# A change to a kernel

A Trainium2 kernel in Tile for eight cores. Each change is traced through the code before it is run; then its result is given, and at the end why.

## The inputs

From the reference program:

~~~python
kernel_name = 'mk_prb_d1_jaxref_r8_c0c512'
~~~

The reference program's inputs, by name, type and shape, before any split over the cores:

~~~text
L0_attn_hidden_states: bfloat16 [2, 512, 512]
L0_attn_qkv_w: bfloat16 [12288, 512]
L0_attn_out_w: bfloat16 [512, 4096]
L0_attn_gate_w: bfloat16 [4096, 512]
L0_attn_norm_w: bfloat16 [4096]
L0_ffn_W_base: bfloat16 [512, 512]
L0_ffn_b_base: bfloat16 [512]
L0_ffn_W_router: bfloat16 [8, 512]
L0_ffn_A: bfloat16 [8, 16, 512]
L0_ffn_B: bfloat16 [8, 512, 16]
~~~

## The kernel

This version passes the check below.

~~~python
import ml_dtypes
import numpy as np
from contextlib import ExitStack
import concourse.bass as bass
from concourse import mybir
F32 = mybir.dt.float32
BF16 = mybir.dt.bfloat16
AF = mybir.ActivationFunctionType
ALU = mybir.AluOpType
GROUPS = [list(range(8))]
ALL = ("core_a", "core_b", "hbm")
PIECES = [
    (0, (0, 1, 2, 3), 0, 512),
    (1, (0,), 0, 512),
    (1, (1,), 0, 512),
    (1, (2,), 0, 512),
    (1, (3,), 0, 256),
    (1, (3,), 256, 512),
]
ZP = [(0, (0, 1, 2, 3)), (1, (0, 1))]
def input_shard_spec():
    return {
        "L0_attn_qkv_w": (ALL, None),
        "L0_attn_gate_w": (ALL, None),
        "L0_attn_out_w": (None, ALL),
        "L0_attn_norm_w": (ALL,),
    }
def _slopes():
    h = np.arange(32, dtype=np.float64) + 1.0
    base = 1.0 / 2.0 ** (8.0 / 32)
    factor = 1.0 - 1 / (31 + 1e-05) + 1e-05
    return (base**h) * factor
def _tables():
    sl = _slopes().reshape(8, 1, 4, 1)
    t = np.arange(128)
    d = (t[None, :] - t[:, None])[None, :, None, :]
    dm = (np.exp(-sl * np.maximum(d, 0)) * (d >= 0)).reshape(8, 128, 512)
    qd = np.broadcast_to(np.exp(-sl * (t + 1.0)), (8, 128, 4, 128)).reshape(8, 128, 512)
    kd = np.exp(-sl[..., 0] * (127.0 - t)[None, :, None])
    kl = np.concatenate([kd, np.broadcast_to(np.exp(-sl[..., 0] * 128.0), (8, 128, 4))], axis=2)
    hi = kl.astype(ml_dtypes.bfloat16)
    lo = kl - hi.astype(np.float64)
    return np.concatenate([dm, qd, hi.astype(np.float64), lo], axis=2).astype(ml_dtypes.bfloat16)
def kernel(tc, ins, outs):
    nc = tc.nc
    x = ins["L0_attn_hidden_states"]
    qkv_w, gate_w = ins["L0_attn_qkv_w"], ins["L0_attn_gate_w"]
    out_w, norm_w = ins["L0_attn_out_w"], ins["L0_attn_norm_w"]
    W_base, b_base = ins["L0_ffn_W_base"], ins["L0_ffn_b_base"]
    W_router, A, B = ins["L0_ffn_W_router"], ins["L0_ffn_A"], ins["L0_ffn_B"]
    out = outs[0]
    table_dram = nc.inline_tensor(_tables(), name="table")
    rp = np.arange(128) % 16
    sel_np = np.zeros((128, 4, 128), ml_dtypes.bfloat16)
    for j in range(4):
        sel_np[np.arange(128), j, 64 + 16 * j + rp] = 1.0
    selx_np = np.zeros((128, 4, 128), ml_dtypes.bfloat16)
    for c in range(4):
        selx_np[np.arange(128), c, 16 * c + rp] = 1.0
        selx_np[np.arange(128), c, 64 + 16 * c + rp] = 1.0
    sel_np = np.concatenate([sel_np[:, 0:2], selx_np], axis=1)
    sel_dram = nc.inline_tensor(sel_np.reshape(128, 768), name="selmat")
    with ExitStack() as ctx:
        cst = ctx.enter_context(tc.tile_pool(name="cst", bufs=1))
        wk = ctx.enter_context(tc.tile_pool(name="wk", bufs=2))
        ps = ctx.enter_context(
            tc.tile_pool(name="ps", bufs=2, space=bass.MemoryType.PSUM)
        )
        ctx.enter_context(tc.manual_schedule())
        BUFS = {"proj": 3, "sc": 2, "at": 2, "misc": 1}
        def psum(shape, dt, tag, name):
            return ps.tile(shape, dt, name=name, tag=tag, bufs=BUFS[tag])
        xt = [cst.tile([128, 512], BF16, name=f"xt{i}") for i in range(4)]
        xt2 = [cst.tile([128, 2, 512], BF16, name=f"xu{i}") for i in range(2)]
        W = cst.tile([128, 4, 4, 384], BF16, name="W")
        gT = cst.tile([128, 4, 512], BF16, name="gT")
        owT = cst.tile([128, 4, 512], BF16, name="owT")
        wbT = cst.tile([128, 4, 512], BF16, name="wbT")
        AT = cst.tile([128, 4, 144], BF16, name="AT")
        TQ = cst.tile([128, 1040], BF16, name="TQ")
        kl = cst.tile([128, 8], F32, name="kl")
        nc.sync.dma_start(out=xt[0][:], in_=x[0, 0:128, :])
        tiny = cst.tile([128, 1], F32, name="tiny")
        warm = cst.tile([128, 512], BF16, name="warm")
        nc.vector.memset(tiny[:], 0.0)
        nc.vector.memset(warm[:], 1.0)
        for j in range(1, 4):
            nc.scalar.dma_start(out=xt[j][:], in_=x[0, 128 * j : 128 * j + 128, :])
        nc.scalar.activation(tiny[:], tiny[:], AF.Silu)
        pid = nc.sync.partition_id()
        for h in range(4):
            nc.sync.dma_start_transpose(W[:, :, h], qkv_w[384 * h : 384 * h + 384, :])
        xo = cst.tile([128, 512], BF16, name="xo")
        sel = cst.tile([128, 6, 128], BF16, name="sel")
        nw = cst.tile([128, 4], BF16, name="nw")
        bb = cst.tile([128, 512], BF16, name="bb")
        wr = cst.tile([16, 512], BF16, name="wr")
        bn = cst.tile([128, 4, 8, 16], BF16, name="bn")
        BT = cst.tile([128, 4, 128], BF16, name="BT")
        def own_loads():
            for b in range(2):
                nc.sync.dma_start(
                    out=xo[64 * b : 64 * b + 64, :],
                    in_=x[b].rearrange("(j s p) c -> s j p c", j=4, s=8)[
                        bass.ds(pid, 1)
                    ].rearrange("s j p c -> (s j) p c"),
                )
        def mid_loads():
            for i in range(2):
                nc.sync.dma_start(
                    out=xt2[i][:],
                    in_=x[1, 256 * i : 256 * i + 256, :].rearrange("(t p) c -> p t c", p=128),
                )
            nc.sync.dma_start(
                out=TQ[:], in_=table_dram[bass.ds(pid, 1)].rearrange("o p c -> (o p) c")
            )
            own_loads()
            with nc.allow_non_contiguous_dma(reason="small"):
                nc.sync.dma_start(out=nw[:], in_=norm_w[:].rearrange("(h p) -> p h", p=128))
            nc.sync.dma_start_transpose(gT[:], gate_w[:, :])
            nc.sync.dma_start_transpose(owT[:], out_w[:, :])
        def bn_loads():
            with nc.allow_non_contiguous_dma(reason="small"):
                for ob in range(4):
                    nc.gpsimd.dma_start(
                        out=bn[:, ob],
                        in_=B[:, 128 * ob : 128 * ob + 128, :].rearrange("e p r -> p e r"),
                    )
        def late_loads():
            nc.gpsimd.memset(wr[:], 0.0)
            nc.gpsimd.dma_start(out=wr[0:8, :], in_=W_router[:, :])
            nc.sync.dma_start(
                out=sel[:], in_=sel_dram[:, :].rearrange("p (a m) -> p a m", a=6)
            )
            with nc.allow_non_contiguous_dma(reason="small"):
                nc.sync.dma_start(
                    out=bb[:],
                    in_=b_base[:].rearrange("(o c) -> o c", o=1).broadcast_to([128, 512]),
                )
            nc.sync.dma_start_transpose(AT[:, :, 0:128], A[:, :, :].rearrange("e r d -> (e r) d"))
            nc.sync.dma_start_transpose(AT[:, :, 128:144], wr[:])
            nc.sync.dma_start_transpose(wbT[:], W_base[:, :])
            nc.sync.dma_start_transpose(BT[:], bn[:].rearrange("p o e r -> p (o e r)"))
        ident = cst.tile([128, 128], BF16, name="ident")
        nc.gpsimd.affine_select(
            out=ident[:], in_=warm[:, 0:128], pattern=[[-1, 128]],
            compare_op=ALU.is_equal, fill=0.0, base=0, channel_multiplier=1,
        )
        mhalf = cst.tile([128, 1], F32, name="mhalf")
        nc.vector.memset(mhalf[:], -0.5)
        pwm = psum([128, 512], F32, "misc", "pwarm")
        NW = 8
        for i in range(NW):
            nc.tensor.matmul(
                pwm[:], warm[:, 0:128], warm[:], start=(i == 0), stop=(i == NW - 1)
            )
        xnT = [cst.tile([128, 4, 512], BF16, name=f"xnT{b}") for b in range(2)]
        xoT = cst.tile([128, 4, 128], BF16, name="xoT")
        def ln_stats(t):
            st = wk.tile([128, 6], F32, name="st", bufs=9)
            mv = wk.tile([128, 2], F32, name="mv", bufs=9)
            nc.vector.bn_stats(st[:], t)
            nc.vector.bn_aggr(mv[:], st[:])
            return mv
        def ln_rstd(mv):
            rs = wk.tile([128, 1], F32, name="rs", bufs=9)
            ve = wk.tile([128, 1], F32, name="ve", bufs=9)
            nc.vector.tensor_scalar(ve[:], mv[:, 1:2], 1e-5, None, op0=ALU.add)
            nc.gpsimd.tensor_tensor(rs[:], ve[:], mhalf[:], op=ALU.pow)
            return mv, rs
        def ln_norm(t, mr):
            mv, rs = mr
            xn = wk.tile([128, 512], BF16, name="xn", bufs=9)
            nc.vector.tensor_scalar(
                xn[:], t, mv[:, 0:1], rs[:], op0=ALU.subtract, op1=ALU.mult
            )
            return xn
        def transp(xn, t):
            for a in range(2):
                pt = psum([128, 2, 128], BF16, "sc", "pt")
                for k in range(2):
                    c = 128 * (2 * a + k)
                    nc.tensor.transpose(pt[:, k], xn[:, c : c + 128], ident[:])
                nc.scalar.copy(xnT[0][:, 2 * a : 2 * a + 2, t : t + 128], pt[:])
        q, v, s_ = {}, {}, {}
        tg = [cst.tile([128, 4, 512], F32, name=f"tg{b}") for b in range(2)]
        def proj_T(b, lhs, dest, func, scale):
            p = psum([128, 512], F32, "proj", "pp")
            for k in range(4):
                nc.tensor.matmul(
                    p[:], lhs(k), xnT[b][:, k], start=(k == 0), stop=(k == 3)
                )
            nc.scalar.activation(dest, p[:], func, scale=scale)
        def proj_v(b, j):
            p = psum([128, 4, 128], F32, "proj", "pv")
            for k in range(4):
                nc.tensor.matmul(
                    p[:], xnT[b][:, k, 128 * j : 128 * j + 128],
                    W[:, k, :, 256:384],
                    start=(k == 0), stop=(k == 3),
                )
            r = cst.tile([128, 4, 128], BF16, name=f"v{b}{j}")
            nc.scalar.activation(r[:], p[:], AF.Silu)
            v[b, j] = r
        KT = {
            (b, i): cst.tile([128, 4, 2, 128], BF16, name=f"K{b}{i}")
            for b in range(2) for i in range(2)
        }
        def kk(b, h, t):
            return KT[b, h // 2][:, t, h % 2]
        def silu_qk(b, h, o, p):
            if o == 0:
                q[b, h] = cst.tile([128, 512], BF16, name=f"q{b}{h}")
                nc.scalar.activation(q[b, h][:], p[:], AF.Silu)
            else:
                nc.scalar.activation(
                    KT[b, h // 2][:, :, h % 2], p[:].rearrange("p (a c) -> p a c", a=4), AF.Silu
                )
        def half_mm(p, h, o, t, w):
            for k in range(4):
                nc.tensor.matmul(
                    p, W[:, k, h, o : o + 128], xnT[0][:, k, t : t + w],
                    start=(k == 0), stop=(k == 3),
                )
        def half_out(p, h, o, c):
            if o == 0:
                if c == 0:
                    q[0, h] = cst.tile([128, 512], BF16, name=f"q0{h}")
                nc.scalar.activation(q[0, h][:, 256 * c : 256 * c + 256], p[:], AF.Silu)
            else:
                nc.scalar.activation(
                    KT[0, h // 2][:, 2 * c : 2 * c + 2, h % 2],
                    p[:].rearrange("p (a c) -> p a c", a=2), AF.Silu,
                )
        def proj_half(h, o, c):
            p = psum([128, 256], F32, "proj", "ph")
            half_mm(p[:], h, o, 256 * c, 256)
            half_out(p, h, o, c)
        def v_head(p, j, h):
            for k in range(4):
                nc.tensor.matmul(
                    p[:, h], xnT[0][:, k, 128 * j : 128 * j + 128], W[:, k, h, 256:384],
                    start=(k == 0), stop=(k == 3),
                )
        def proj_qk(b, h, o):
            p = psum([128, 512], F32, "proj", "pp")
            for k in range(4):
                nc.tensor.matmul(
                    p[:], W[:, k, h, o : o + 128], xnT[b][:, k], start=(k == 0), stop=(k == 3)
                )
            silu_qk(b, h, o, p)
        def proj_q(b, h):
            proj_qk(b, h, 0)
            q_dec(b, h)
        def proj_k(b, h):
            proj_qk(b, h, 128)
        def proj_g(b, h):
            proj_T(
                b, lambda k: gT[:, k, 128 * h : 128 * h + 128], tg[b][:, h], AF.Tanh, 0.5
            )
        def score(b, h):
            p = psum([128, 4, 128], F32, "sc", "psc")
            for t in range(4):
                nc.tensor.matmul(
                    p[:, t], kk(b, h, t), q[b, h][:, 128 * t : 128 * t + 128],
                    start=True, stop=True,
                )
            s = wk.tile([128, 4, 128], BF16, name="s", bufs=8)
            nc.vector.tensor_tensor(
                s[:], p[:],
                TQ[:, 128 * h : 128 * h + 128]
                .rearrange("p (o c) -> p o c", o=1)
                .broadcast_to([128, 4, 128]),
                op=ALU.mult,
            )
            s_[b, h] = s
        kt, vd, qd, KV = {}, {}, {}, {}
        def k_tok(b, i):
            kt[b, i] = cst.tile([128, 6, 128], BF16, name=f"kt{b}{i}")
            nc.sync.dma_start_transpose(
                kt[b, i][:], KT[b, i][:, 0:3].rearrange("p t h c -> p (t h c)")
            )
        def q_dec(b, h):
            qd[b, h] = cst.tile([128, 3, 128], BF16, name=f"qd{b}{h}")
            nc.gpsimd.tensor_tensor(
                qd[b, h][:],
                q[b, h][:, 128:512].rearrange("p (t c) -> p t c", t=3),
                TQ[:, 512 + 128 * h : 640 + 128 * h]
                .rearrange("p (o c) -> p o c", o=1)
                .broadcast_to([128, 3, 128]),
                op=ALU.mult,
            )
        def v_dec(b, j, eng="dve"):
            vd[b, j] = cst.tile([128, 4, 128], BF16, name=f"vd{b}{j}")
            if eng == "pool":
                nc.gpsimd.tensor_tensor(
                    vd[b, j][:], v[b, j][:],
                    kl[:, 0:4].rearrange("p (h o) -> p h o", o=1).broadcast_to([128, 4, 128]),
                    op=ALU.mult,
                )
                return
            for h in range(4):
                nc.vector.tensor_scalar(
                    vd[b, j][:, h], v[b, j][:, h], kl[:, h : h + 1], None, op0=ALU.mult
                )
        def state(b, j):
            p = psum([128, 4, 128], F32, "proj", "pkv")
            for h in range(4):
                nc.tensor.matmul(
                    p[:, h], kt[b, h // 2][:, 2 * j + h % 2], vd[b, j][:, h],
                    start=True, stop=True,
                )
            KV[b, j] = cst.tile([128, 4, 128], BF16, name=f"KV{b}{j}")
            if j == 0:
                nc.scalar.copy(KV[b, j][:], p[:])
                return
            for h in range(4):
                nc.vector.scalar_tensor_tensor(
                    KV[b, j][:, h], KV[b, j - 1][:, h], kl[:, 4 + h : 5 + h], p[:, h],
                    op0=ALU.mult, op1=ALU.add,
                )
        y, sq, pa_ = {}, {}, {}
        def av(b, i, tag="at", hs=(0, 1, 2, 3)):
            n = len(hs)
            pa = psum([128, n, 128], F32, tag, "pa")
            for h in hs:
                ops = [(v[b, i][:, h], s_[b, h][:, i])]
                if i:
                    ops.append((KV[b, i - 1][:, h], qd[b, h][:, i - 1]))
                for m, (lt, rh) in enumerate(ops):
                    nc.tensor.matmul(
                        pa[:, h - hs[0]], lt, rh, start=(m == 0), stop=(m == len(ops) - 1)
                    )
            if hs[0] == 0:
                y[b, i] = wk.tile([128, 4, 128], BF16, name="y", bufs=4)
                sq[b, i] = wk.tile([128, 4, 128], BF16, name="sq", bufs=4)
            hr = slice(hs[0], hs[0] + n)
            nc.vector.scalar_tensor_tensor(
                y[b, i][:, hr], tg[b][:, hr, 128 * i : 128 * i + 128], 1.0, pa[:],
                op0=ALU.add, op1=ALU.mult,
            )
            pa_[b, i, hs[0]] = pa, hr
        pq_ = {}
        def square(b, i, h0=0):
            pa, hr = pa_[b, i, h0]
            nc.scalar.activation(sq[b, i][:, hr], pa[:], AF.Square)
        sa = {}
        def sumh(b, i):
            hf = wk.tile([128, 2, 128], BF16, name="hf", bufs=4)
            nc.vector.tensor_tensor(hf[:], sq[b, i][:, 0:2], sq[b, i][:, 2:4], op=ALU.add)
            sa[b, i] = hf
        def ssq(b, i):
            if i == 0:
                pq_[b] = psum([128, 4], F32, "misc", "pq")
            src = sa.get((b, i))
            n = 4 if src is None else 2
            if src is None:
                src = sq[b, i]
            for h in range(n):
                nc.tensor.matmul(
                    pq_[b][:, i : i + 1], src[:, h], warm[:, 0:1],
                    start=(h == 0), stop=(h == n - 1),
                )
        ow2 = cst.tile([128, 4, 512], BF16, name="ow2")
        nwf = cst.tile([128, 4], F32, name="nwf")
        def prep_ow():
            nc.vector.tensor_scalar(nwf[:], nw[:], 32.0, None, op0=ALU.mult)
            for h in range(4):
                nc.vector.tensor_scalar(
                    ow2[:, h], owT[:, h], nwf[:, h : h + 1], None, op0=ALU.mult
                )
        NE = range(len(PIECES))
        SH = [[128, len(js), hi - lo] for _, js, lo, hi in PIECES]
        po = [cst.tile(SH[e], BF16, name=f"po{e}") for e in NE]
        rc = [cst.tile(SH[e], BF16, name=f"rc{e}") if e else None for e in NE]
        rd = cst.tile([64, 512], BF16, name="rd")
        ev = [cst.tile(SH[e], BF16, name=f"ev{e}") for e in NE]
        zs = [cst.tile([128, len(js)], F32, name=f"zs{z}") for z, (_, js) in enumerate(ZP)]
        zrows = [slice(64 * b + 16 * js[0], 64 * b + 16 * js[-1] + 16) for b, js in ZP]
        zrt = [cst.tile([128, 8], F32, name=f"zr{z}") for z in range(len(ZP))]
        zr = [zrt[z][zrows[z], :] for z in range(len(ZP))]
        def outproj(b, j, c0=0, c1=512, tag="proj", eng="act"):
            for e, (pb, js, lo, hi) in enumerate(PIECES):
                if pb == b and j in js and lo <= c0 and c1 <= hi:
                    break
            p = psum([128, c1 - c0], F32, tag, "po")
            for h in range(4):
                nc.tensor.matmul(
                    p[:], y[b, j][:, h], ow2[:, h, c0:c1], start=(h == 0), stop=(h == 3)
                )
            dst = po[e][:, js.index(j), c0 - lo : c1 - lo]
            if eng == "act":
                nc.scalar.copy(dst, p[:])
            else:
                nc.vector.tensor_copy(dst, p[:])
        base = cst.tile([128, 512], F32, name="base")
        F = {}
        def ffn_b():
            ph = psum([128, 136], F32, "proj", "phl")
            for k in range(4):
                nc.tensor.matmul(ph[:], xoT[:, k], AT[:, k, 0:136], start=(k == 0), stop=(k == 3))
            lg = wk.tile([128, 8], F32, name="lg")
            hh = wk.tile([128, 128], F32, name="hh")
            nc.vector.tensor_copy(lg[:], ph[:, 128:136])
            nc.vector.tensor_copy(hh[:], ph[:, 0:128])
            mx = wk.tile([128, 8], F32, name="mx")
            ix = wk.tile([128, 8], mybir.dt.uint32, name="ix")
            nc.vector.max(out=mx[:], in_=lg[:])
            nc.vector.max_index(out=ix[:], in_max=mx[:], in_values=lg[:])
            ixf = wk.tile([128, 2], F32, name="ixf")
            nc.vector.tensor_copy(ixf[:], ix[:, 0:2])
            df = wk.tile([128, 1], F32, name="df")
            nc.vector.tensor_tensor(df[:], mx[:, 0:1], mx[:, 1:2], op=ALU.subtract)
            th = wk.tile([128, 1], F32, name="th")
            nc.scalar.activation(th[:], df[:], AF.Tanh, scale=0.5)
            io8 = wk.tile([128, 8], F32, name="io8")
            nc.gpsimd.iota(
                io8[:], pattern=[[1, 8]], base=0, channel_multiplier=0,
                allow_small_or_imprecise_dtypes=True,
            )
            xb = wk.tile([128, 512], F32, name="xb")
            nc.gpsimd.tensor_tensor(xb[:], xo[:], bb[:], op=ALU.add)
            F.update(th=th, io8=io8, xb=xb, hh=hh, ixf=ixf)
        def ffn_c():
            w12 = wk.tile([128, 2], F32, name="w12")
            nc.vector.tensor_scalar(w12[:, 0:1], F["th"][:], 1.0, None, op0=ALU.add)
            nc.vector.tensor_scalar(
                w12[:, 1:2], F["th"][:], -1.0, 1.0, op0=ALU.mult, op1=ALU.add
            )
            cb = wk.tile([128, 2, 8], F32, name="cb")
            for i in range(2):
                nc.vector.tensor_scalar(
                    cb[:, i], F["io8"][:], F["ixf"][:, i : i + 1], w12[:, i : i + 1],
                    op0=ALU.is_equal, op1=ALU.mult,
                )
            cmb = wk.tile([128, 8], F32, name="cmb")
            nc.vector.tensor_tensor(cmb[:], cb[:, 0], cb[:, 1], op=ALU.add)
            hw = wk.tile([128, 8, 16], BF16, name="hw")
            nc.vector.tensor_tensor(
                hw[:], F["hh"][:].rearrange("p (e r) -> p e r", e=8),
                cmb[:].rearrange("p (e o) -> p e o", o=1).broadcast_to([128, 8, 16]),
                op=ALU.mult,
            )
            F["hw"] = hw
        def ffn_d():
            pw = psum([128, 128], BF16, "proj", "pw")
            nc.tensor.transpose(pw[:], F["hw"][:].rearrange("p e r -> p (e r)"), ident[:])
            hwT = wk.tile([128, 128], BF16, name="hwT")
            nc.vector.tensor_copy(hwT[:], pw[:])
            pf = psum([128, 512], F32, "proj", "pf")
            for k in range(4):
                nc.tensor.matmul(pf[:], xoT[:, k], wbT[:, k], start=(k == 0), stop=False)
            nc.tensor.matmul(pf[:], hwT[:], BT[:].rearrange("p o c -> p (o c)"), start=False, stop=True)
            nc.vector.tensor_tensor(base[:], pf[:], F["xb"][:], op=ALU.add)
        rr = [cst.tile([128, 1], F32, name=f"rr{b}") for b in range(2)]
        def z_send(z):
            b, js = ZP[z]
            nc.vector.tensor_scalar(
                zs[z][:], pq_[b][:, js[0] : js[-1] + 1], 4096 * 1e-5 / 8, None, op0=ALU.add
            )
            s = SEMS.pop(0)
            inc = cc.remote_dma_broadcast_einops(
                zr[z], zs[z][:], remote_sem=s,
                rearrange="R (S p) j -> S (j p) R", sizes={"p": 16},
            )
            cc.wait_inc(s, inc, acquire=[zr[z]])
        def z_finish(z):
            b, js = ZP[z]
            o = zrows[z]
            ms = wk.tile([128, 1], F32, name="ms")
            nc.vector.tensor_reduce(
                ms[o, :], zr[z], axis=mybir.AxisListType.X, op=ALU.add
            )
            nc.gpsimd.tensor_tensor(rr[b][o, :], ms[o, :], mhalf[o, :], op=ALU.pow)
        zx = cst.tile([128, 2, 4], F32, name="zx")
        zxr = cst.tile([128, 8], F32, name="zxr")
        rrx = cst.tile([128, 1], F32, name="rrx")
        XR = {3: slice(0, 64), 4: slice(64, 128), 5: slice(64, 128)}
        bxt = [cst.tile([128, n, 128 // n], F32, name=f"bx{n}") for n in (1, 2)]
        bx = {3: bxt[0][:, 0], 4: bxt[1][:, 0], 5: bxt[1][:, 1]}
        rx = {
            e: cst.tile([128, (PIECES[e][3] - PIECES[e][2]) // 4], BF16, name=f"rx{e}")
            for e in (3, 4, 5)
        }
        def base_x(n):
            o = 64 * (n - 1)
            r = 96 + 16 * (n - 1)
            for c in range(4):
                nc.sync.dma_start(
                    out=bxt[n - 1][o + 16 * c : o + 16 * c + 16],
                    in_=base[r : r + 16, :].rearrange("p (n c f) -> p n c f", n=n, c=4)[:, :, c],
                )
        def zx_send():
            nc.vector.tensor_scalar(
                zx[:],
                pq_[1][:, 2:4].rearrange("p (j o) -> p j o", o=1).broadcast_to([128, 2, 4]),
                4096 * 1e-5 / 8, None, op0=ALU.add,
            )
            s = SEMS.pop(0)
            inc = cc.remote_dma_broadcast_einops(
                zxr[:], zx[:].rearrange("p j c -> p (j c)"), remote_sem=s,
                rearrange="R (S p) j -> S (j p) R", sizes={"p": 16},
            )
            cc.wait_inc(s, inc, acquire=[zxr[:]])
        def zx_finish():
            ms = wk.tile([128, 1], F32, name="msx")
            nc.vector.tensor_reduce(ms[:], zxr[:], axis=mybir.AxisListType.X, op=ALU.add)
            nc.gpsimd.tensor_tensor(rrx[:], ms[:], mhalf[:], op=ALU.pow)
        def reduce_x(e, tag):
            b, js, c0, c1 = PIECES[e]
            w = (c1 - c0) // 4
            pr = psum([128, w], F32, tag, "prx")
            for c in range(4):
                nc.tensor.matmul(
                    pr[:], sel[:, 2 + c], rc[e][:, 0, w * c : w * c + w],
                    start=(c == 0), stop=(c == 3),
                )
            o = XR[e]
            nc.vector.scalar_tensor_tensor(
                rx[e][o, :], pr[o, :], rrx[o, :], bx[e][o], op0=ALU.mult, op1=ALU.add
            )
        def gather_x(e, eng):
            s = SEMS.pop(0)
            dst = ev[e][:, 0].rearrange("p (c f) -> p c f", c=4)
            inc = cc.remote_dma_broadcast_einops(
                dst, rx[e][XR[e], :], remote_sem=s,
                repeat="R (c p) f -> S (R p) c f", sizes={"p": 16},
            )
            cc.wait_inc(s, inc, acquire=[dst])
            store(e, eng)
        def a2a(e):
            s = SEMS.pop(0)
            inc = cc.remote_dma_broadcast_einops(
                rc[e][:], po[e][:], remote_sem=s,
                rearrange="R (S p) j c -> S (R p) j c", sizes={"p": 16},
            )
            cc.wait_inc(s, inc, acquire=[rc[e][:]])
        res = [cst.tile([128, SH[e][2]], BF16, name=f"res{e}") for e in NE]
        def reduce(e, tag="sc"):
            b, js, c0, c1 = PIECES[e]
            pr = psum([128, c1 - c0], F32, tag, "pr")
            nc.tensor.matmul(pr[:], sel[:, js[0]], rc[e][:, 0], start=True, stop=True)
            lo = 64 * b + 32 * (js[0] // 2)
            o = slice(lo, lo + 32)
            nc.vector.scalar_tensor_tensor(
                res[e][o, :], pr[o, :], rr[b][o, 0:1], base[o, c0:c1],
                op0=ALU.mult, op1=ALU.add,
            )
        def scatter0():
            s = SEMS.pop(0)
            inc = cc.remote_dma_broadcast_einops(
                rd[:], po[0][:], remote_sem=s, op=ALU.add,
                reduce="R (S p) j c -> S (j p) c", sizes={"p": 16},
            )
            cc.wait_inc(s, inc, acquire=[rd[:]], acquire_for_writing=[po[0][:]])
        def reduce0():
            nc.vector.scalar_tensor_tensor(
                res[0][0:64, :], rd[:], rr[0][0:64, 0:1], base[0:64, :],
                op0=ALU.mult, op1=ALU.add,
            )
        def gather(e, eng=None):
            b, js, c0, c1 = PIECES[e]
            r0 = 64 * b + 16 * js[0]
            s = SEMS.pop(0)
            inc = cc.remote_dma_broadcast_einops(
                ev[e][:], res[e][r0 : r0 + 16 * len(js), :], remote_sem=s,
                repeat="R (j p) c -> S (R p) j c", sizes={"p": 16},
            )
            cc.wait_inc(s, inc, acquire=[ev[e][:]])
            if eng is not False:
                store(e, eng)
        def store(e, eng=None):
            b, js, c0, c1 = PIECES[e]
            (eng or nc.sync).dma_start(
                out=out[b, 128 * js[0] : 128 * js[-1] + 128, c0:c1].rearrange(
                    "(j q) c -> q j c", q=128
                ),
                in_=ev[e][:],
            )
        mv = [ln_stats(xt[0][:])]
        rs0 = ln_rstd(mv[0])
        mv.append(ln_stats(xt[1][:]))
        transp(ln_norm(xt[0][:], rs0), 0)
        rs1 = ln_rstd(mv[1])
        pv = [psum([128, 4, 128], F32, "at", "pv") for _ in range(2)]
        p0 = [psum([128, 256], F32, "proj", "ph") for _ in range(2)]
        def first(j, ks):
            t = slice(128 * j, 128 * j + 128)
            for k in ks:
                for o in (0, 128):
                    nc.tensor.matmul(
                        p0[o // 128][:, t], W[:, k, 0, o : o + 128], xnT[0][:, k, t],
                        start=(k == 0), stop=(k == 3),
                    )
                nc.tensor.matmul(
                    pv[j][:, 0], xnT[0][:, k, t], W[:, k, 0, 256:384],
                    start=(k == 0), stop=(k == 3),
                )
        first(0, (0, 1))
        transp(ln_norm(xt[1][:], rs1), 128)
        first(0, (2, 3))
        rs23 = []
        for j in (2, 3):
            mv.append(ln_stats(xt[j][:]))
            rs23.append(ln_rstd(mv[j]))
        for j in (2, 3):
            nc.sync.dma_start_transpose(
                xnT[0][:, :, 128 * j : 128 * j + 128], ln_norm(xt[j][:], rs23[j - 2])[:]
            )
        mid_loads()
        first(1, range(4))
        for o in (0, 128):
            half_out(p0[o // 128], 0, o, 0)
        for h in range(1, 4):
            proj_half(h, 0, 0)
            proj_half(h, 128, 0)
            for j in range(2):
                v_head(pv[j], j, h)
        for j in range(2):
            v[0, j] = cst.tile([128, 4, 128], BF16, name=f"v0{j}")
            nc.scalar.activation(v[0, j][:], pv[j][:], AF.Silu)
        XB = [xt2[0][:, 0], xt2[0][:, 1], xt2[1][:, 0], xt2[1][:, 1]]
        mst = [wk.tile([128, 6], F32, name="st", bufs=9) for _ in XB]
        mmv = [wk.tile([128, 2], F32, name="mv", bufs=9) for _ in XB]
        m, bxn = {}, {}
        def b1_stage(i, a):
            if a == 0:
                nc.vector.bn_stats(mst[i][:], XB[i])
            elif a == 1:
                nc.vector.bn_aggr(mmv[i][:], mst[i][:])
            elif a == 2:
                m[i] = ln_rstd(mmv[i])
            else:
                bxn[i] = ln_norm(XB[i], m[i])
        def b1_transp(i):
            nc.sync.dma_start_transpose(xnT[1][:, :, 128 * i : 128 * i + 128], bxn[i][:])
        for i, a in ((0, 0), (1, 0), (0, 1), (1, 1), (0, 2), (1, 2), (2, 0), (3, 0)):
            b1_stage(i, a)
        proj_half(0, 0, 1)
        proj_half(0, 128, 1)
        for i, a in ((2, 1), (0, 3), (3, 1), (1, 3), (2, 2), (3, 2)):
            b1_stage(i, a)
        nc.vector.tensor_tensor(kl[:], TQ[:, 1024:1032], TQ[:, 1032:1040], op=ALU.add)
        for j in range(2):
            v_dec(0, j, "pool")
        proj_half(1, 0, 1)
        proj_half(1, 128, 1)
        score(0, 0)
        proj_half(2, 0, 1)
        proj_half(2, 128, 1)
        b1_stage(2, 3)
        score(0, 1)
        b1_stage(3, 3)
        k_tok(0, 0)
        proj_half(3, 0, 1)
        proj_half(3, 128, 1)
        k_tok(0, 1)
        for i in range(4):
            b1_transp(i)
        proj_v(0, 2)
        score(0, 2)
        mo = ln_rstd(ln_stats(xo[:]))
        for h in range(4):
            q_dec(0, h)
        bn_loads()
        proj_v(0, 3)
        score(0, 3)
        v_dec(0, 2)
        nc.sync.dma_start_transpose(xoT[:], ln_norm(xo[:], mo)[:])
        prep_ow()
        late_loads()
        proj_g(0, 0)
        proj_g(0, 1)
        state(0, 0)
        proj_g(0, 2)
        state(0, 1)
        proj_g(0, 3)
        av(0, 0)
        av(0, 1)
        state(0, 2)
        square(0, 0)
        square(0, 1)
        outproj(0, 0)
        outproj(0, 1)
        sumh(0, 0)
        sumh(0, 1)
        proj_k(1, 0)
        ssq(0, 0)
        ssq(0, 1)
        proj_k(1, 1)
        k_tok(1, 0)
        av(0, 2)
        square(0, 2)
        proj_k(1, 2)
        av(0, 3)
        square(0, 3)
        proj_k(1, 3)
        k_tok(1, 1)
        sumh(0, 2)
        outproj(0, 2)
        ssq(0, 2)
        sumh(0, 3)
        proj_q(1, 0)
        outproj(0, 3)
        ssq(0, 3)
        proj_q(1, 1)
        score(1, 0)
        seen = cst.tile([1, 8], BF16, name="seen")
        for i, t in enumerate((wbT, BT, xoT, AT, owT, xnT[1], kt[0, 1], kt[1, 1])):
            nc.gpsimd.tensor_copy(seen[:, i : i + 1], t[0:1, 0, 0:1])
        with tc.collective(
            replica_groups=GROUPS, shared_outs=[rd[:], zr[0]], shared_ins=[po[0][:]], sems=2
        ) as cc:
            SEMS = list(cc.sems)
            z_send(0)
            scatter0()
            proj_q(1, 2)
            score(1, 1)
            proj_q(1, 3)
            ffn_b()
            score(1, 2)
            proj_v(1, 0)
            v_dec(1, 0)
            z_finish(0)
            score(1, 3)
            ffn_c()
            proj_v(1, 1)
            v_dec(1, 1)
            proj_g(1, 0)
            state(1, 0)
            proj_g(1, 1)
            ffn_d()
            state(1, 1)
        with tc.collective(
            replica_groups=GROUPS,
            shared_outs=[t[:] for t in rc[1:] + ev + [zxr]] + zr[1:],
            sems=len(ZP) + 2 * len(PIECES) - 1,
        ) as cc:
            SEMS = list(cc.sems)
            reduce0()
            gather(0)
            base_x(1)
            base_x(2)
            proj_g(1, 2)
            proj_g(1, 3)
            av(1, 0)
            av(1, 1)
            square(1, 0)
            square(1, 1)
            proj_v(1, 2)
            outproj(1, 0)
            sumh(1, 0)
            ssq(1, 0)
            ssq(1, 1)
            z_send(1)
            a2a(1)
            v_dec(1, 2)
            proj_v(1, 3)
            z_finish(1)
            state(1, 2)
            av(1, 2)
            square(1, 2)
            outproj(1, 1)
            a2a(2)
            reduce(1, "at")
            gather(1)
            av(1, 3, "sc", (0, 1))
            square(1, 3, 0)
            av(1, 3, "sc", (2, 3))
            square(1, 3, 2)
            outproj(1, 2, 0, 256)
            outproj(1, 2, 256, 512)
            ssq(1, 2)
            ssq(1, 3)
            zx_send()
            a2a(3)
            reduce(2, "at")
            outproj(1, 3, 0, 256)
            a2a(4)
            outproj(1, 3, 256, 512)
            zx_finish()
            a2a(5)
            gather(2, nc.scalar)
            for e in (3, 4, 5):
                reduce_x(e, "at" if e == 5 else "sc")
                gather_x(e, nc.scalar if e == 3 else nc.sync)
~~~

## The check

Each version is built for the chip and then run in the instruction-level simulator with its race detector on. The run must end, and the outputs must be finite and agree with the reference within bounds. A version can fail by a data race, a semaphore race, a deadlock, NaN or inf, wrong values, a read of memory that it has not written, or a refusal by the build. The simulator fills memory that was never written with NaN and refuses most reads of bytes that still belong to an earlier tile. Tile gives a tile its slot at its first write; tiles of one tag take their slots in the order in which the code first writes them, while other ready work may be reordered; a deadlock over slots is found when the kernel is built.

## Change 1, to the kernel above

~~~diff
--- before.py
+++ after.py
@@ -395,6 +395,16 @@
                 nc.vector.tensor_copy(dst, p[:])
         base = cst.tile([128, 512], F32, name="base")
         F = {}
+        io8 = wk.tile([128, 8], F32, name="io8")
+        nc.gpsimd.iota(
+            io8[:], pattern=[[1, 8]], base=0, channel_multiplier=0,
+            allow_small_or_imprecise_dtypes=True,
+        )
+        F["io8"] = io8
+        def xb_load():
+            xb = wk.tile([128, 512], F32, name="xb")
+            nc.gpsimd.tensor_tensor(xb[:], xo[:], bb[:], op=ALU.add)
+            F["xb"] = xb
         def ffn_b():
             ph = psum([128, 136], F32, "proj", "phl")
             for k in range(4):
@@ -413,14 +423,7 @@
             nc.vector.tensor_tensor(df[:], mx[:, 0:1], mx[:, 1:2], op=ALU.subtract)
             th = wk.tile([128, 1], F32, name="th")
             nc.scalar.activation(th[:], df[:], AF.Tanh, scale=0.5)
-            io8 = wk.tile([128, 8], F32, name="io8")
-            nc.gpsimd.iota(
-                io8[:], pattern=[[1, 8]], base=0, channel_multiplier=0,
-                allow_small_or_imprecise_dtypes=True,
-            )
-            xb = wk.tile([128, 512], F32, name="xb")
-            nc.gpsimd.tensor_tensor(xb[:], xo[:], bb[:], op=ALU.add)
-            F.update(th=th, io8=io8, xb=xb, hh=hh, ixf=ixf)
+            F.update(th=th, hh=hh, ixf=ixf)
         def ffn_c():
             w12 = wk.tile([128, 2], F32, name="w12")
             nc.vector.tensor_scalar(w12[:, 0:1], F["th"][:], 1.0, None, op0=ALU.add)
@@ -634,23 +637,25 @@
                 bxn[i] = ln_norm(XB[i], m[i])
         def b1_transp(i):
             nc.sync.dma_start_transpose(xnT[1][:, :, 128 * i : 128 * i + 128], bxn[i][:])
-        for i, a in ((0, 0), (1, 0), (0, 1), (1, 1), (0, 2), (1, 2), (2, 0), (3, 0)):
-            b1_stage(i, a)
+        def b1_stages(*st):
+            for i, a in st:
+                b1_stage(i, a)
+        b1_stages((0, 0), (1, 0))
+        nc.vector.tensor_tensor(kl[:], TQ[:, 1024:1032], TQ[:, 1032:1040], op=ALU.add)
+        b1_stages((0, 1), (1, 1), (0, 2), (1, 2))
+        for j in range(2):
+            v_dec(0, j, "pool")
+        b1_stages((2, 0), (3, 0))
         proj_half(0, 0, 1)
         proj_half(0, 128, 1)
-        for i, a in ((2, 1), (0, 3), (3, 1), (1, 3), (2, 2), (3, 2)):
-            b1_stage(i, a)
-        nc.vector.tensor_tensor(kl[:], TQ[:, 1024:1032], TQ[:, 1032:1040], op=ALU.add)
-        for j in range(2):
-            v_dec(0, j, "pool")
+        b1_stages((2, 1), (0, 3), (3, 1), (1, 3), (2, 2), (3, 2))
         proj_half(1, 0, 1)
         proj_half(1, 128, 1)
         score(0, 0)
         proj_half(2, 0, 1)
         proj_half(2, 128, 1)
-        b1_stage(2, 3)
         score(0, 1)
-        b1_stage(3, 3)
+        b1_stages((2, 3), (3, 3))
         k_tok(0, 0)
         proj_half(3, 0, 1)
         proj_half(3, 128, 1)
@@ -659,24 +664,25 @@
             b1_transp(i)
         proj_v(0, 2)
         score(0, 2)
-        mo = ln_rstd(ln_stats(xo[:]))
         for h in range(4):
             q_dec(0, h)
+        proj_g(0, 0)
+        score(0, 3)
+        prep_ow()
+        mo = ln_rstd(ln_stats(xo[:]))
         bn_loads()
-        proj_v(0, 3)
-        score(0, 3)
-        v_dec(0, 2)
-        nc.sync.dma_start_transpose(xoT[:], ln_norm(xo[:], mo)[:])
-        prep_ow()
-        late_loads()
-        proj_g(0, 0)
+        xb_load()
         proj_g(0, 1)
+        proj_g(0, 2)
         state(0, 0)
-        proj_g(0, 2)
-        state(0, 1)
         proj_g(0, 3)
         av(0, 0)
         av(0, 1)
+        state(0, 1)
+        nc.sync.dma_start_transpose(xoT[:], ln_norm(xo[:], mo)[:])
+        late_loads()
+        proj_v(0, 3)
+        v_dec(0, 2)
         state(0, 2)
         square(0, 0)
         square(0, 1)
@@ -719,18 +725,17 @@
             proj_q(1, 3)
             ffn_b()
             score(1, 2)
+            ffn_c()
             proj_v(1, 0)
             v_dec(1, 0)
             z_finish(0)
             score(1, 3)
-            ffn_c()
             proj_v(1, 1)
             v_dec(1, 1)
+            ffn_d()
+            state(1, 0)
             proj_g(1, 0)
-            state(1, 0)
             proj_g(1, 1)
-            ffn_d()
-            state(1, 1)
         with tc.collective(
             replica_groups=GROUPS,
             shared_outs=[t[:] for t in rc[1:] + ev + [zxr]] + zr[1:],
@@ -741,6 +746,7 @@
             gather(0)
             base_x(1)
             base_x(2)
+            state(1, 1)
             proj_g(1, 2)
             proj_g(1, 3)
             av(1, 0)
@@ -756,10 +762,10 @@
             a2a(1)
             v_dec(1, 2)
             proj_v(1, 3)
-            z_finish(1)
             state(1, 2)
             av(1, 2)
             square(1, 2)
+            z_finish(1)
             outproj(1, 1)
             a2a(2)
             reduce(1, "at")
~~~

### Trace

1. The hunks in order.
 - Hunk 1 (before `ffn_b`): creates `io8` in pool `wk` and runs its iota on GpSimd at setup. It also defines `xb_load()`, which writes a `wk` tile `xb` from `xo` and `bb`.
 - Hunk 2 (`ffn_b`): drops the iota and the `xb` add; `F.update` keeps `th`, `hh`, `ixf`.
 - Hunk 3: the `kl` add and `v_dec(0, j, "pool")` move ahead of `proj_half(0, 0, 1)`; the batch-1 stages are regrouped through `b1_stages`.
 - Hunk 4: reorders `proj_g(0, *)`, `score(0, 3)`, `prep_ow`, `bn_loads`, the states, the avs, `late_loads`, `proj_v(0, 3)` and `v_dec(0, 2)`; inserts `xb_load()`.
 - Hunk 5 (first collective): `ffn_c` and `ffn_d` move earlier; `state(1, 1)` leaves.
 - Hunk 6: `state(1, 1)` lands in the second collective after `base_x(2)`.
 - Hunk 7: `z_finish(1)` moves after `square(1, 2)`.

2. Early `io8`. The iota writes a [128, 8] F32 SBUF tile before anything reads it, and `ffn_c` reads `F["io8"]` much later. The tag `io8` has two slots and a single tile, so no later write evicts it. The operand is SBUF, which GpSimd may write. This closes.

3. `kl` earlier. It reads `TQ[:, 1024:1032]` and `TQ[:, 1032:1040]`. `TQ` is written whole (1040 columns) by `table_dram[bass.ds(pid, 1)]` in `mid_loads()`, which runs before `first(1, range(4))`, hence before the new position. The first `v_dec(0, 0, "pool")` reads `v[0, 0]` and `kl[:, 0:4]`; `v[0, j]` is written by the `AF.Silu` activation on `pv[j]` a few lines earlier. Both trips, j = 0 and 1, have their sources.

4. Batch-1 stages. Per index the order in the new text is:
 - i = 0: 0, 1, 2, then 3.
 - i = 1: the same.
 - i = 2: 0, 1, 2, then 3 after `score(0, 1)`.
 - i = 3: the same.
 `b1_transp(i)` needs `bxn[i]`, and all four exist before its loop. The counts on `st`, `mv`, `rs`, `ve` and `xn` do not change: 4 + 4 + 1 = 9 statistics against `bufs=9`. No slot is reused.

5. Hunk 4, each moved reader against its writer.
 - `proj_g(0, 0)` reads `gT`, written in `mid_loads()`.
 - `prep_ow()` reads `nw` and `owT`, both also from `mid_loads()`.
 - `mo = ln_rstd(ln_stats(xo[:]))` reads `xo`, from `own_loads()`, which `mid_loads()` calls.
 - `bn_loads()` writes only `bn`.
 - `xb_load()` executes `nc.gpsimd.tensor_tensor(xb[:], xo[:], bb[:], op=ALU.add)`. `xo` is written. Who writes `bb` before this?

6. Search for writers of `bb`. The tile is made by `bb = cst.tile([128, 512], BF16, name="bb")`, which writes nothing. The only write is `out=bb[:]` with `in_=b_base[:]...broadcast_to([128, 512])`, inside `late_loads()`. `late_loads()` is called once, and in the new text that call stands after `xb_load()`, `proj_g(0, 1)`, `proj_g(0, 2)`, `state(0, 0)`, `proj_g(0, 3)`, `av(0, 0)`, `av(0, 1)`, `state(0, 1)` and the `xoT` transpose. Neither `mid_loads()` nor `bn_loads()` is altered by the diff, and no other load names `bb`.

7. Could scheduling repair this order? The add is traced first and the DMA second. A dependency from tracked accesses then runs from the read to the later write: the DMA into `bb` would be held behind the add, not the reverse. The kernel also enters `tc.manual_schedule()`. So no edge makes the add wait for the bias. In the old text `ffn_b()` ran inside the first collective, long after `late_loads()`, so its read of `bb` followed the DMA. The moved read has lost that writer. All 128 × 512 elements of `bb` are unwritten when read, and the tile has not had its first write, so it has not received a slot from one.

8. Consequence of that read. If the simulator let it through, `xb` would be NaN, `base` would inherit it through `F["xb"]` in `ffn_d`, and the results would be NaN. The access itself comes first: a read of memory that nothing has written.

9. Rest of hunk 4, briefly.
 - `av(0, 0)` needs `s_[0, h]` for h = 0..3; `score(0, 3)` precedes it.
 - `av(0, 1)` needs `KV[0, 0]`, written by `state(0, 0)`.
 - `state(0, 2)` needs `vd[0, 2]`, now made just before it; `v[0, 2]` comes from `proj_v(0, 2)`.
 - `av(0, 3)` needs `v[0, 3]` and `KV[0, 2]`, both earlier.
 - `late_loads()` still follows `bn_loads()`, so `BT` reads a written `bn`.

10. Collectives.
 - `ffn_c` reads `th`, `hh`, `ixf` from `ffn_b`, which still precedes it.
 - `ffn_d` reads `hw` after `ffn_c`, and `base_x` reads `base` later.
 - `state(1, 1)` reads `KV[1, 0]` and `vd[1, 1]`, both from the first block, and writes `KV[1, 1]` ahead of its first reader, `av(1, 2)`.
 - `z_finish(1)` still precedes `reduce(1, "at")`, which reads `rr[1]`.
 These orders hold.

11. Forecast. One fault is certain on every schedule: `xb_load()` reads `bb` ahead of its only writer in `late_loads()`. It should surface as a read of never-written memory. NaN spread is the downstream form, and a complaint at build time about a tile with no first write is a lesser possibility. The other moves find their operands ready.

Verdict before the run: it reads memory that it has not written, or goes out of bounds (chance of passing: 3 in 100).

### Result

The version read memory that it had not written, or went out of bounds.

~~~text
concourse.bass_interp.WorkerFailure: Worker process crashed during simulation: 1 (exit code 1), 2 (exit code 1), 3 (exit code 1), 4 (exit code 1), 5 (exit code 1), 6 (exit code 1), 7 (exit code 1), 8 (exit code 1)
Worker 1 raised RuntimeError: Attempt to read data for sbuf tensor bb_136 (id: 24) accessed memory that's uninitialized
(The other workers' errors are in this exception's `raised`, and on stderr.)
~~~

## Trying a fix

Steps 5 to 7 found this: `bb_136` in the message is the tile `bb`, read by the add in `xb_load()` before `late_loads()` writes it. The add must follow that DMA; calling it straight after `late_loads()` keeps it out of `ffn_b()` and leaves the load order alone.

~~~diff
--- before.py
+++ after.py
@@ -672,5 +672,4 @@
         mo = ln_rstd(ln_stats(xo[:]))
         bn_loads()
-        xb_load()
         proj_g(0, 1)
         proj_g(0, 2)
@@ -682,4 +681,5 @@
         nc.sync.dma_start_transpose(xoT[:], ln_norm(xo[:], mo)[:])
         late_loads()
+        xb_load()
         proj_v(0, 3)
         v_dec(0, 2)
~~~

The add is now traced after the DMA into `bb`, so it waits for the bias, and `ffn_d` still comes later. The Pool queue now waits at this point for a Sync load. That load precedes the transposes that need Pool's `wr`, already issued, so no cycle appears. No tile or slot is added. The remaining risk is a fault in the other moves, in PSUM slots or the collectives, that the early crash hid. Chance of passing: 88 in 100.

The patched version passed the check.

The run confirms that with the add traced after the load of `bb` the whole program passes in the simulator; the patched version was not run on a chip. It tests no regrouping of change 1 alone. The patch cures the fault and gives up only the add's place ahead of `proj_g(0, 1)`; `xb_load()` stays out of `ffn_b()`. Moving the DMA into `bb` ahead of the early call was another place to mend, untried.

## Why change 1 failed

The deciding rule comes from how Tile tracks accesses: a read waits only for writes traced before it, and a write traced later is ordered after the read instead. Before the change the add stood in `ffn_b()`, called in the first collective, long after `late_loads()`, and that order protected it.

On a chip the results would not be safe either (not run): the add would take whatever SBUF held instead of the bias, and `ffn_d()` adds `xb` into `base`, which feeds the results.

The trace in hindsight. Step 6 decided it, by listing the writers of `bb` and finding only the one in `late_loads()`; step 7 closed the escape by the direction of the dependency. The result also settles step 11's lesser possibility of a complaint at build time: the program was built, and the simulation stopped it. Step 4's count of nine statistics against `bufs=9` holds on recount: `mv` for four batch-0 tiles, four `mmv`, and one for `xo`. The orders accepted in steps 9 and 10 also stand in the patched version, which passed. Step 10 misnames the first reader of `KV[1, 1]`: `state(1, 2)` reads it as `KV[b, j - 1]` and stands before `av(1, 2)`. `state(1, 1)` precedes both, so the order it accepted still holds.

To carry over. When an instruction is moved earlier or split out of a helper, list every operand's writers and check that each write whose data the instruction needs is traced before the new position; a load grouped in another helper, such as `late_loads()`, may come after it.
